# A change to a kernel

A Trainium2 kernel in raw Bass. Each change is traced through the code before it is run; then its result is given, and at the end why.

## The inputs

From the reference program:

~~~python
kernel_name = 'mk_metaformer_d2_conv_nhwc768_r4_f30307'
~~~

The reference program's inputs, by name, type and shape:

~~~text
x: float32 [4, 32, 32, 192]
L0_conv_qkv_w: float32 [576, 192]
L0_conv_qkv_b: float32 [576]
L0_conv_proj_w: float32 [192, 192]
L0_conv_proj_b: float32 [192]
L0_conv_rel_pos_h: float32 [63, 16]
L0_conv_rel_pos_w: float32 [63, 16]
L0_ffn_gate_w: float32 [8, 192]
L0_ffn_gate_bank: float32 [8, 192, 384]
L0_ffn_up_bank: float32 [8, 192, 384]
L0_ffn_down_bank: float32 [8, 384, 192]
L1_conv_qkv_w: float32 [576, 192]
L1_conv_qkv_b: float32 [576]
L1_conv_proj_w: float32 [192, 192]
L1_conv_proj_b: float32 [192]
L1_conv_rel_pos_h: float32 [63, 16]
L1_conv_rel_pos_w: float32 [63, 16]
L1_ffn_ln1_g: float32 [192]
L1_ffn_ln1_b: float32 [192]
L1_ffn_in_w: float32 [576, 192]
L1_ffn_in_b: float32 [576]
L1_ffn_out_w: float32 [192, 192]
L1_ffn_out_b: float32 [192]
L1_ffn_mlp_w1: float32 [192, 768]
L1_ffn_mlp_b1: float32 [768]
L1_ffn_mlp_w2: float32 [768, 192]
L1_ffn_mlp_b2: float32 [192]
L1_ffn_ln2_g: float32 [192]
L1_ffn_ln2_b: float32 [192]
L1_ffn_gate_w: float32 [4, 192]
L1_ffn_gate_b: float32 [4]
L1_ffn_exp_w1: float32 [4, 192, 768]
L1_ffn_exp_b1: float32 [4, 768]
L1_ffn_exp_w2: float32 [4, 768, 192]
L1_ffn_exp_b2: float32 [4, 192]
~~~

## The kernel

This version passes the check below. Parts that the changes do not touch are left out, as marked.

~~~python
from contextlib import ExitStack
import numpy as np
import concourse.bass as bass
from concourse import mybir
F32 = mybir.dt.float32
F16 = mybir.dt.float16
U32 = mybir.dt.uint32
ALU = mybir.AluOpType
ACT = mybir.ActivationFunctionType
AX = mybir.AxisListType
B, SIDE, C, NH, HD = 4, 32, 192, 12, 16
L = SIDE * SIDE
T = B * L
P = 128
TILES = T // P
CHUNK = 512
C0, C1 = P, C - P
GROUPS = 3
GH = NH // GROUPS
GW = GH * HD
KT = L // P
QSIDE = SIDE // 2
# ... lines 23 to 25 left out
HALF, HALVES = C // 2, 2 * B
R_REL = 0
R_QK = 64
R_MAX = 96
R_LOW = 97
R_END = R_LOW + HD
QUARTERS = 4
def ts(i, n):
    return bass.ts(i, n)
class Pool:
# ... lines 36 to 39 left out
    def __exit__(self, *what):
        if what[0] is None:
            nc, sems = self.nc, self.sems
            with nc.Block() as block:
                @block.sync
                def _(sp):
# ... lines 46 to 48 left out
    def sb(self, name, width, dt=F32, parts=P):
        return self.stack.enter_context(self.nc.sbuf_tensor(f"{self.name}_{name}", [parts, width], dt))
    def ps(self, name, width=CHUNK):
        return self.stack.enter_context(self.nc.psum_tensor(f"{self.name}_{name}", [P, width], F32))
    def sem(self, name):
        s = self.stack.enter_context(self.nc.semaphore(f"{self.name}_{name}"))
        self.sems.append(s)
        return s
# ... lines 57 to 63 left out
def layer_norm(nc, name, src, eps, stats, turned_to, ident, gain=None, shift=None, parts=None):
    with Pool(nc, name) as m:
        mean, mdiff, vsum, var, std, rstd = (m.sb(n, TILES) for n in ("mean", "mdiff", "vsum", "var", "std", "rstd"))
        s_chain, s_std = m.sem("chain"), m.sem("std")
        s_norm, s_turned, s_evac = m.sem("norm"), m.sem("turned"), m.sem("evac")
        s_hi, s_lo, s_f32 = m.sem("hi"), m.sem("lo"), m.sem("f32")
        nrm = [m.sb(f"nrm{u}", 4 * C) for u in range(2)]
# ... lines 71 to 73 left out
        with nc.Block() as block:
            @block.vector
            def _(dve):
# ... lines 77 to 103 left out
                if parts is not None:
                    xa_hi, xa_lo, xb = parts
# ... lines 106 to 113 left out
                    dve.wait_ge(s_lo, TILES // 2)
            @block.scalar
            def _(act):
                act.wait_ge(s_chain, VAR)
                act.activation(std[:, :], var[:, :], ACT.Sqrt).then_inc(s_std, 1)
                with act.Fori(0, TILES // 8) as it:
                    for u in range(2):
                        act.wait_ge(s_turned, it * 2 + (u + 3))
                        cols = ts(it * 2 + u, CHUNK)
                        for k, (tile, n) in enumerate(((t0[u], C0), (t1[u], C1))):
                            scale = 1.0 if gain is None else gain[0:n, k:k + 1]
                            bias = 0.0 if shift is None else shift[0:n, k:k + 1]
                            act.activation(turned_to[k][0:n, cols], tile[0:n, :], ACT.Identity,
                                           bias=bias, scale=scale).then_inc(s_f32, 1)
                            if parts is not None:
                                act.activation(parts[2 * k][0:n, cols], tile[0:n, :], ACT.Identity,
                                               bias=bias, scale=scale).then_inc(s_hi, 1)
                        act.wait_ge(s_f32, it * 4 + (2 * u + 2))
                        if parts is not None:
                            act.wait_ge(s_hi, it * 4 + (2 * u + 2))
                        act.sem_inc(s_evac, 2)
            @block.tensor
            def _(pe):
                pe.sem_inc(s_evac, 4)
                with pe.Fori(0, TILES // 8) as it:
                    for u in range(2):
                        pe.wait_ge(s_norm, it * 8 + (4 * u + 4))
                        pe.wait_ge(s_evac, it * 4 + (2 * u + 2))
                        for j in range(4):
                            pe.transpose(t0[u][:, j * P:(j + 1) * P], nrm[u][:, j * C:j * C + C0], ident)
# ... lines 144 to 150 stand in the diff
    CHUNKS = T // CHUNK
# ... lines 152 to 158 stand in the diff
    with Pool(nc, name) as m:
        if rel:
            sent = m.sb("sent", 4 * T, F16)
            rhi, rlo = ([[sent[:, (2 * i + k) * T:(2 * i + k + 1) * T], t[:, k * T:(k + 1) * T]] for k in range(2)]
                        for i, t in enumerate(spare))
            wide = sent[:, :].bitcast(F32)
        else:
            wide = m.sb("wide", 2 * TC * C)[:, :]
        room = [wide[:, k * TC * C:(k + 1) * TC * C] for k in range(2 + (2 * LAG if back else 0))]
        nrm, ring = room[0:2], [room[2 + 2 * r:4 + 2 * r] for r in range(LAG if back else 0)]
        high, low = m.sb("high", GROUPS * T, F16), m.sb("low", GROUPS * T, F16)
# ... lines 170 to 178 stand in the diff
            mean0, rstd0 = m.sb("mean0", TILES), m.sb("rstd0", TILES)
        t0, t1 = m.ps("t0"), m.ps("t1")
# ... lines 181 to 187 stand in the diff
        s_init, s_th, s_tabs = m.sem("init"), m.sem("th"), m.sem("tabs")
        s_add, s_inner, s_stats = m.sem("add"), m.sem("inner"), m.sem("stats")
# ... lines 190 to 196 stand in the diff
            tab = [m.sb(f"tab{k}", REACH, parts=GW) for k in range(2)]
            th = [m.sb(f"th{k}", REACH, F16) for k in range(2)]
# ... lines 199 to 209 stand in the diff
            return slice(b * NH + g * GH, b * NH + (g + 1) * GH)
        def store_qk(queue, b, g, s, done):
            for part, buf in enumerate((high, low)):
                queue.dma_start(scratch["qk"][s, heads_of(b, g), part, :, :],
                                buf[s * GW:(s + 1) * GW, g * T + b * L:g * T + (b + 1) * L]).then_inc(done, 16)
        def store_rel(queue, g, k, b, half, part, bufs):
            rows = scratch["rel"][k, heads_of(b, g), half, part]
            queue.dma_start(rows.rearrange("h r n -> r h n"),
                            bufs[k][g % 2][C1 * half:C1 * (half + 1), b * L:(b + 1) * L]
                            ).then_inc(kept["rel"][k][g], 16)
        with nc.Block() as block:
            @block.sync
            def _(sp):
                if load:
                    for b in range(B):
                        sp.dma_start(src[:, b * KT * C:(b + 1) * KT * C].rearrange("p (t f) -> p t f", t=KT),
                                     load["x"][b * L:(b + 1) * L, :].rearrange("(t p) f -> p t f", p=P)
                                     ).then_inc(s_x[b], 16)
                        if b == 0:
                            sp.dma_start(ident, load["ident"]).then_inc(s_ident, 16)
                sp.dma_start(raw_a[:, 0:2 * C], w["wqk"][0:C0, :]).then_inc(s_w, 16)
                sp.dma_start(raw_a[:, 2 * C:W], w["wv"][0:C0, :]).then_inc(s_w, 16)
                for half in range(2):
# ... lines 233 to 240 stand in the diff
                            sp.dma_start(raw[k][h * HD:(h + 1) * HD, :], w[key]).then_inc(s_tab, 16)
                    sp.dma_start(own[:, :], w["own"]).then_inc(s_tab, 16)
                for b in range(B):
                    for g in range(GROUPS):
                        sp.wait_ge(s_lo, (2 * b + 1) * GROUPS + g + 1)
                        for s in range(2 if rel else 1):
                            store_qk(sp, b, g, s, kept["qk"][g])
                if rel:
                    for g in range(GROUPS):
# ... lines 250 to 255 left out
            def _(pool):
                def gather(c):
                    if c >= LAG:
                        pool.wait_ge(s_add, 2 * TC * (c - LAG + 1))
                    for k in range(2):
                        for j in range(TC):
                            t = c * TC + j
                            pool.indirect_dma_start(
                                ring[c % LAG][k][:, j * C:(j + 1) * C], None, scratch["yd"][:, :],
                                bass.IndirectOffsetOnAxis(back["give"][:, k * TILES + t:k * TILES + t + 1], 0)
                                ).then_inc(back["sems"][c], 16)
                if back:
                    gather(0)
                pool.memset(bl[C1:P, :], 0.0).then_inc(s_zero, 1)
                pool.memset(ones[:, :], 1.0).then_inc(s_zero, 1)
# ... lines 271 to 273 left out
                if load:
                    pool.dma_start(load["ident16"], load["a"]["ident16"]).then_inc(s_const, 16)
                    pool.dma_start(load["iota"], load["a"]["iota"].broadcast_to([P, 8])).then_inc(s_const, 16)
                    for k, key in enumerate(("ln1_g", "ln1_b", "ln2_g", "ln2_b")):
                        pool.dma_start(load["cols"][:, 2 * k:2 * k + 1], load["a"][key][0:C0, :]).then_inc(s_const, 16)
                        pool.dma_start(load["cols"][0:C1, 2 * k + 1:2 * k + 2],
                                       load["a"][key][C0:C, :]).then_inc(s_const, 16)
# ... lines 281 to 284 left out
                if not rel:
                    for b in range(B):
                        for g in range(GROUPS):
                            pool.wait_ge(s_lo, (2 * b + 1) * GROUPS + g + 1)
                            store_qk(pool, b, g, 1, kept["keys"])
            @block.tensor
            def _(pe):
                def turn_over(c):
                    pe.wait_ge(s_norm, TC * (c + 1))
                    if c:
                        pe.wait_ge(s_xlo, 2 * c)
                    for j in range(TC):
                        pe.transpose(t0[:, j * P:(j + 1) * P], nrm[c % 2][:, j * C:j * C + C0], ident)
                        ins = pe.transpose(t1[0:C1, j * P:(j + 1) * P], nrm[c % 2][:, j * C + C0:(j + 1) * C], ident)
                    ins.then_inc(s_turned, 1)
                def turned(c, g):
                    cols, wide, n = slice(c * CHUNK, (c + 1) * CHUNK), slice(g * P, (g + 1) * P), c * GROUPS + g
                    if g == 0:
# ... lines 303 to 308 stand in the diff
                    pe.matmul(bank, ah[:, wide], xa_lo[:, cols], start=False, stop=False)
                    pe.matmul(bank, bh[:, wide], xb[:, cols], start=False, stop=False)
                    pe.matmul(bank, bl[:, wide], xb[:, cols], start=False, stop=False)
                    pe.matmul(bank, cl[:, wide], ones[:, :], start=False, stop=True).then_inc(s_qk, 1)
                def values(t):
                    if t >= 3:
                        pe.wait_ge(s_vt, t - 2)
                    bank, tokens = vp[t % 3][:, 0:C], slice(t * P, (t + 1) * P)
                    pe.matmul(bank, xa_hi[:, tokens], ah[:, 2 * C:W], start=True, stop=False)
# ... lines 318 to 338 stand in the diff
                pe.wait_ge(s_zero, 5)
                pe.wait_ge(s_th, 3)
                pe.wait_ge(s_vt, TILES)
                pe.wait_ge(s_lo, CHUNKS * GROUPS)
                for g in range(GROUPS):
# ... lines 344 to 350 stand in the diff
                                pe.wait_ge(s_rlo, n - 7)
                            for j in range(4):
                                r = 4 * qq + j
                                reach = slice((SIDE - 1 - r) * GH, (2 * SIDE - 1 - r) * GH)
                                wh, wl = th[k][:, reach], tl[k][:, reach]
                                out = row_bank(rp[n % 8], k, j)
                                if k:
                                    both = column_of(by_x[g], r)
                                    pe.matmul(out, wh, both, start=True, stop=False)
# ... lines 360 to 366 left out
            def _(dve):
                half = stats[:, :].rearrange("p (t s) -> p s t", s=6)
                def spread(first, count, center, done):
                    s = slice(first, first + count)
                    dve.tensor_tensor(center[:, s], half[:, 1, s], half[:, 4, s], ALU.add).then_inc(s_mom, 1)
                    dve.tensor_tensor(mdiff[:, s], half[:, 1, s], half[:, 4, s], ALU.subtract).then_inc(s_mom, 1)
# ... lines 373 to 381 left out
                def settle(first, count, center, factor, done):
# ... lines 383 to 394 left out
                    dve.scalar_tensor_tensor(out=away[:, s], in0=center[:, s], scalar=-1.0, in1=factor[:, s],
                                             op0=ALU.mult, op1=ALU.mult).then_inc(s_rstd, 1)
                sets = 1 if hidden else 0
                def prepare(c):
                    if back:
                        dve.wait_ge(back["sems"][c], 16 * 2 * TC)
                        for k in range(2):
                            if k:
                                dve.wait_ge(s_add, 2 * TC * c + TC)
                            for j in range(TC):
                                t = TC * c + j
                                cols = slice(t * C, (t + 1) * C)
                                dve.scalar_tensor_tensor(out=src[:, cols], in0=ring[c % LAG][k][:, j * C:(j + 1) * C],
                                                         scalar=back["top"][:, k * TILES + t:k * TILES + t + 1],
                                                         in1=src[:, cols], op0=ALU.mult, op1=ALU.add).then_inc(s_add, 1)
                        dve.wait_ge(s_add, 2 * TC * (c + 1))
                    if TC * c % SET:
                        return
                    tiles = range(TC * c, TC * c + SET)
                    if load:
                        dve.wait_ge(s_x[c // 2], 16)
                    if hidden:
                        for t in tiles:
                            dve.tensor_scalar(src[:, ts(t, C)], hidden["x"][:, ts(t, C)], mean0[:, t:t + 1],
                                              rstd0[:, t:t + 1], ALU.subtract, ALU.mult).then_inc(s_inner, 1)
                        dve.wait_ge(s_inner, TC * c + SET)
                    for t in tiles:
                        dve.bn_stats(stats[:, ts(t, 6)], src[:, ts(t, C)]).then_inc(s_stats, 1)
                    dve.wait_ge(s_stats, TC * c + SET)
                    spread(TC * c, SET, mean, TC * c // SET + sets)
# ... lines 425 to 439 stand in the diff
                    if hidden:
                        dve.wait_ge(s_f32, 2 * c + 2)
                    upper, under = (t[:, cols] for t in hidden["turned"]) if hidden else (t0[:, :], t1[:, :])
                    dve.tensor_tensor(xa_lo[:, cols], upper, xa_hi[:, cols], ALU.subtract).then_inc(s_xlo, 1)
# ... lines 444 to 462 stand in the diff
                    spread(0, TILES, mean0, 0)
                    settle(0, TILES, mean0, rstd0, 0)
                    dve.wait_ge(s_rstd, 5)
                else:
                    if load:
                        prepare(0)
                dve.wait_ge(s_w, 7 * 16)
                for t in (raw_a, raw_b, raw_c):
                    dve.tensor_scalar(queries_of(t), queries_of(t), float(HD) ** -0.5, None, ALU.mult).then_inc(s_q, 1)
                if not load:
                    prepare(0)
                finish(0)
                dve.wait_ge(s_wh, 4)
                for n, (raws, tops, lows) in enumerate(((raw_a[:, :], ah[:, :], al[:, :]),
                                                        (raw_b[0:C1, :], bh[0:C1, :], bl[0:C1, :]),
# ... lines 478 to 492 stand in the diff
                            dims = [GW, 2 * SIDE - 1, GH]
                            dve.tensor_tensor(tab[k][:, :].rearrange("p (i h) -> p i h", h=GH),
                                              raw[k][:, :].unsqueeze(2).broadcast_to(dims),
                                              own[:, :].unsqueeze(1).broadcast_to(dims), ALU.mult).then_inc(s_init, 1)
                    if rel and c == 3:
                        dve.wait_ge(s_th, 2)
                        for k in range(2):
                            dve.tensor_tensor(tl[k][0:GW, :], tab[k][:, :], th[k][0:GW, :],
                                              ALU.subtract).then_inc(s_tabs, 1)
                if rel:
                    for n in range(GROUPS * 16):
                        u, k, qq = n // 16 % 2, n // 8 % 2, n % 8
                        dve.wait_ge(s_rhi, n + 1)
                        out_of, out, top = rel_views(rp[n % 8], rlo[k][u], rhi[k][u], k, qq)
                        dve.tensor_tensor(out, out_of, top, ALU.subtract).then_inc(s_rlo, 1)
                dve.wait_ge(s_vt, TILES)
            @block.scalar
            def _(act):
                sets = 1 if hidden else 0
                def root(first, count, done):
                    s = slice(first, first + count)
# ... lines 514 to 523 stand in the diff
                    for j in range(TC):
                        t = TC * c + j
                        act.activation(nrm[c % 2][:, j * C:(j + 1) * C], src[:, ts(t, C)], ACT.Identity,
                                       bias=away[:, t:t + 1], scale=rstd[:, t:t + 1]).then_inc(s_norm, 1)
                def high_parts(c):
                    cols = slice(c * CHUNK, (c + 1) * CHUNK)
                    act.wait_ge(s_turned, c + 1)
                    for k, (tile, n, out) in enumerate(((t0, C0, xa_hi), (t1, C1, xb))):
                        if hidden:
                            gain, shift = hidden["gain"][0:n, k:k + 1], hidden["shift"][0:n, k:k + 1]
                            act.activation(hidden["turned"][k][0:n, cols], tile[0:n, :], ACT.Identity, bias=shift,
                                           scale=gain).then_inc(s_f32, 1)
                            act.activation(out[0:n, cols], tile[0:n, :], ACT.Identity, bias=shift,
                                           scale=gain).then_inc(s_xhi, 1)
                        else:
                            act.activation(out[0:n, cols], tile[0:n, :], ACT.Identity).then_inc(s_xhi, 1)
                def high_of(c, g):
                    n = c * GROUPS + g
# ... lines 542 to 555 stand in the diff
                    root(0, SET, 0)
                act.wait_ge(s_q, 3)
                act.activation(ah[:, :], raw_a[:, :], ACT.Identity, scale=W_SCALE).then_inc(s_wh, 1)
                act.activation(bh[:, :], raw_b[:, :], ACT.Identity, scale=W_SCALE).then_inc(s_wh, 1)
# ... lines 560 to 576 stand in the diff
                            act.activation(th[k][0:GW, :], tab[k][:, :], ACT.Identity).then_inc(s_th, 1)
# ... lines 578 to 584 stand in the diff
                        if old_g >= 0:
                            act.wait_ge(s_rhi, old_g * 16 + 8 * old_k + 8)
                        if g == 2:
                            act.wait_ge(kept["rel"][k][0], 256 * (past + 1))
                        for qq in range(8):
                            n = g * 16 + 8 * k + qq
                            act.wait_ge(s_rel, n + 1)
                            out_of, out, _ = rel_views(rp[n % 8], rhi[k][g % 2], rhi[k][g % 2], k, qq)
                            act.activation(out, out_of, ACT.Identity).then_inc(s_rhi, 1)
                            if old_g >= 0:
                                store_rel(act, old_g, old_k, qq // 2, qq % 2, 0, rhi)
                act.wait_ge(s_rhi, GROUPS * 16)
# ... lines 597 to 609 left out
        src = bank[:, :].rearrange("p (b s m) -> p b s m", b=B, s=2)
# ... lines 611 to 613 left out
        src = bank[:, :].rearrange("p (j n y) -> p n y j", j=4, y=QSIDE)
# ... lines 615 to 617 left out
def attention(nc, name, vt, rel, scratch, hot, ident16, by_pool, res, wo, bo, stats=None, room=None, spots=None, spare=None,
              ctx=None, kept=None):
    with Pool(nc, name) as m:
# ... lines 621 to 632 left out
        halves = 2 if rel else 1
        RANK = 64 if rel else 3 * HD
# ... lines 635 to 647 left out
        bias = m.sb("bias", C)
# ... lines 649 to 661 left out
        s_ones = m.sem("ones")
# ... lines 663 to 675 left out
        def queries(h, version, first, count):
            at = (h * versions + version) * L + first
# ... lines 678 to 680 left out
        def load(sp, pair, u):
# ... lines 682 to 744 left out
        for step in range(1, KT + 1):
# ... lines 746 to 755 left out
        def use_bank(pe, pair, pos, item, u, skip=()):
# ... lines 757 to 776 left out
            else:
                n = item[1]
                h, qi, c = n % 2, n // 4, n // 2 % 2
                rows = slice(64 * h, 64 * h + RANK)
# ... lines 781 to 784 left out
        def score(pe, pair, u, h, kt, first=False):
# ... lines 786 to 793 left out
            for c, base in CHUNK_ROWS:
                rows = slice(0, R_END) if rel else slice(base, base + R_END - R_QK)
# ... lines 796 to 872 left out
        def project(pe):
            pe.wait_ge(s_pwl, 1)
            pe.wait_ge(s_e, PAIRS * 16)
            for i in range(TILES // 2):
# ... lines 877 to 885 left out
                for t in range(2 * i, 2 * i + 2):
                    out = bank[:, t % 2 * C:(t % 2 + 1) * C]
                    for j in range(2):
                        at = slice((j * B + b) * L + t % KT * P, (j * B + b) * L + (t % KT + 1) * P)
# ... lines 890 to 913 left out
        def low_last(engine, c):
            cols, at = slice(c * CHUNK, (c + 1) * CHUNK), slice((HALVES - 1) * L + c * CHUNK,
# ... lines 916 to 921 left out
        with nc.Block() as block:
            @block.sync
            def _(sp):
# ... lines 925 to 975 left out
            def _(pool):
# ... lines 977 to 1008 left out
            def _(pe):
# ... lines 1010 to 1025 left out
            def _(dve):
                projected(dve)
                for u in range(RING):
                    ones = vs[u][:, :].rearrange("p (k f) -> p k f", f=32)
# ... lines 1030 to 1113 left out
    def __init__(self, m, xt, w, experts, iota, bias=None, b2=None):
        self.xt, self.w, self.experts, self.bias, self.b2 = xt, w, experts, bias, b2
# ... lines 1116 to 1127 left out
        self.s_l, self.s_copy, self.s_turned = m.sem("logit"), m.sem("lcopy"), m.sem("lturned")
# ... lines 1129 to 1140 left out
        for t, src in zip(self.gw, (self.w[0:C0, :], self.w[C0:C, :])):
# ... lines 1142 to 1248 left out
W_SCALE = 64.0
def feed_forward(nc, name, parts, room, res, blocks, mt, w_up, w_down, ident, gate_bank=None, b_up=None, gate=None,
                 b_down=None, stats=None, final=None):
# ... lines 1252 to 1259 left out
    xa_hi, xa_lo, xb = parts
# ... lines 1261 to 1265 left out
        bl = [m.sb(f"bl{i}", hid, F16) for i in range(nm)]
# ... lines 1267 to 1278 left out
        s_wh, s_wl, s_b, s_zero = m.sem("wh"), m.sem("wl"), m.sem("b"), m.sem("zero")
# ... lines 1280 to 1472 left out
                def finish(chunk):
                    if final is not None:
                        cols = ts(chunk, 4 * C)
                        dve.tensor_tensor(res[:, cols], res[:, cols], final[0][:, cols], ALU.add).then_inc(s_fin, 1)
                    elif stats is not None:
                        for t in range(4):
                            tile = chunk * 4 + t
                            dve.bn_stats(stats[:, ts(tile, 6)], res[:, ts(tile, C)]).then_inc(s_fin, 1)
# ... lines 1481 to 1527 left out
SPAN = 256
I32 = mybir.dt.int32
def routed_experts(nc, name, res, rows, room, wide, stats, eps, ident, a, scratch, sent, back, experts, mt, w_gate,
# ... lines 1531 to 1533 left out
    SLOTS = BLOCKS * SPAN // P
    PAIR = 2 * TILES
# ... lines 1536 to 1539 left out
    RAW = 4 * bw + mt * C
    UNITS = 4
    xn, yd = scratch["xn"], scratch["yd"]
    with Pool(nc, name) as m:
        ah, al, bh, bl = ([m.sb(f"{n}{i}", hid, F16) for i in range(2)] for n in ("ah", "al", "bh", "bl"))
        dh, dl = (m.sb(n, experts * mt * C, F16) for n in ("dh", "dl"))
        spare = [wide[:, r * RAW:(r + 1) * RAW] for r in range(2)] + [m.sb(f"raw{r}", RAW)[:, :] for r in range(2)]
# ... lines 1547 to 1550 left out
        upper, ones = m.sb("upper", P, F16), m.sb("ones", P, F16)
# ... lines 1552 to 1554 left out
        mean, mdiff, vsum, var, std, rstd = (m.sb(n, TILES) for n in ("mean", "mdiff", "vsum", "var", "std", "rstd"))
# ... lines 1556 to 1564 left out
        take = m.sb("take", SLOTS, U32)
# ... lines 1566 to 1570 left out
        at = PAIR * SLOTS
        hh = [half[0][:, at + u * mt * SPAN:at + (u + 1) * mt * SPAN] for u in range(2)]
        hl = [half[0][:, at + (2 + u) * mt * SPAN:at + (3 + u) * mt * SPAN] for u in range(2)]
        at = (PAIR * SLOTS + 1) // 2
        fetched = [room[1][:, at + u * 2 * C:at + (u + 1) * 2 * C] for u in range(AHEAD)]
        done = [rows[:, at + u * 2 * C:at + (u + 1) * 2 * C] for u in range(AHEAD)]
        at = PAIR * P
        rest = wide[:, :].bitcast(F16)
        xhi, xlo, xb = ([rest[:, at + (2 * k + u) * SPAN:at + (2 * k + u + 1) * SPAN] for u in range(2)] for k in range(3))
        at = (at + 6 * SPAN) // 2
# ... lines 1581 to 1585 left out
        turned, units, sums = banks[0:2], banks[2:6], banks[6:8]
# ... lines 1587 to 1589 left out
        s_chain, s_std, s_norm, s_xn = m.sem("chain"), m.sem("std"), m.sem("norm"), m.sem("xn")
# ... lines 1591 to 1593 left out
        s_hi, s_lo, s_tr = m.sem("xhi"), m.sem("xlo"), m.sem("trans")
# ... lines 1595 to 1603 left out
        with nc.Block() as block:
            @block.sync
            def _(sp):
# ... lines 1607 to 1638 left out
            def _(pool):
# ... lines 1640 to 1662 left out
            def _(pe):
# ... lines 1664 to 1760 left out
            def _(act):
                def split_high(blk):
# ... lines 1763 to 1767 left out
                    act.activation(dh[:, blk * mt * C:(blk + 1) * mt * C], raw_d[r], ACT.Identity,
                                   scale=W_SCALE).then_inc(s_wh, 1)
# ... lines 1770 to 1802 left out
                for b in range(BLOCKS):
                    for k in range(mt):
# ... lines 1805 to 1808 left out
                        act.activation(s_buf[n % 2], units[n % UNITS][:, 0:SPAN], ACT.Silu,
                                       scale=1.0 / W_SCALE).then_inc(s_s, 1)
# ... lines 1811 to 1820 left out
            def _(dve):
# ... lines 1822 to 1951 left out
def turn(nc, name, src, parts, ident):
    xa_hi, xa_lo, xb = parts
    with Pool(nc, name) as m:
        t0 = [m.ps(f"t0{u}") for u in range(2)]
        t1 = [m.ps(f"t1{u}") for u in range(2)]
        s_t, s_hi, s_lo = m.sem("turned"), m.sem("hi"), m.sem("lo")
        with nc.Block() as block:
            @block.tensor
            def _(pe):
# ... lines 1961 to 1969 left out
            def _(act):
# ... lines 1971 to 1976 left out
            def _(dve):
# ... lines 1978 to 1983 left out
def build(nc, a, out, stop=99):
    with ExitStack() as ctx:
        def sb(name, width, dt=F32, parts=P):
            return ctx.enter_context(nc.sbuf_tensor(name, [parts, width], dt))
        x = sb("x", TILES * C)
        y = sb("y", TILES * C)
        vt = sb("vt", TILES * C)
        xt = [sb("xt0", T), sb("xt1", T)]
        ident, ident16 = sb("ident", P), sb("ident16", P, F16)
        iota, cols = sb("iota", 8), sb("cols", 8)
        stats = sb("stats", TILES * 6)
        scratch = {
            "qk": nc.dram_tensor("qk_parts", [2, B * NH, 2, HD, L], F16, kind="Internal").ap(),
            "rel": nc.dram_tensor("rel_parts", [2, B * NH, 2, 2, QSIDE, L], F16, kind="Internal").ap(),
            "o": nc.dram_tensor("o_sums", [B * NH // 2, P, CHUNK], F32, kind="Internal").ap(),
            "xn": nc.dram_tensor("normed_rows", [T, C], F32, kind="Internal").ap(),
# ... lines 2000 to 2003 left out
        sent = {k: [ctx.enter_context(nc.semaphore(f"{k}{r}_by_pool")) for r in range(n)] for k, n in (("fetch", 3), ("back", T // CHUNK))}
        back = {"top": sb("top", 2 * TILES), "give": sb("give", 2 * TILES, U32), "sems": sent["back"]}
        kept = {"past": 0, "qk": [ctx.enter_context(nc.semaphore(f"qk{g}_stored")) for g in range(GROUPS)],
                "keys": ctx.enter_context(nc.semaphore("keys_stored")),
                "const": ctx.enter_context(nc.semaphore("const_by_pool")),
                "rel": [[ctx.enter_context(nc.semaphore(f"rel{k}{g}_stored")) for g in range(GROUPS)] for k in range(2)]}
        idn = ident[:, :]
        def thirds(tile):
            wide = tile[:, :].bitcast(F16)
            return [wide[:, T * k:T * (k + 1)] for k in range(3)]
        parts = thirds(vt)
        hidden = [t[:, :].bitcast(F16) for t in xt]
        room = [t[:, 0:T].bitcast(F16) for t in (xt[0], xt[1], y)]
# ... lines 2017 to 2033 stand in the diff
                      hidden={"x": x, "gain": cols[:, 0:2], "shift": cols[:, 2:4], "turned": [t[:, :] for t in xt]})
        stages.append(hidden_qkv)
        stages.append(lambda: attention(nc, "f1att", vt, False, scratch, None, ident16[:, :], by_pool, y, a["f1_wo"], a["f1_bo"],
                                        ctx=[t[0:HALF, :] for t in hidden], kept=kept))
        stages.append(lambda: turn(nc, "f1turn", y, parts, idn))
        stages.append(lambda: feed_forward(nc, "mlp", parts, hidden, y, 1, 6, a["mlp_w1"], a["mlp_w2"], idn, b_up=a["mlp_b1"], b_down=a["mlp_b2"], stats=stats))
        stages.append(lambda: layer_norm(nc, "xm", y, 1e-5, stats, xt, idn, gain=cols[:, 4:6], shift=cols[:, 6:8],
                                         parts=parts))
        stages.append(lambda: feed_forward(nc, "moe", parts, hidden, y, 4, 6, a["exp_w1"], a["exp_w2"], idn, b_up=a["exp_b1"],
                                           gate=dict(xt=xt, w=a["f1_gate"], experts=4, iota=iota[:, :], bias=a["f1_gate_b"],
                                                     b2=a["exp_b2"]), final=(x, out)))
        for s in stages[:stop]:
            s()
def _attn(inputs, l, qkv_w, qkv_b, proj_w, proj_b):
    w, bias = np.asarray(inputs[qkv_w]), np.asarray(inputs[qkv_b])
    q, k, v = w[0:C], w[C:2 * C], w[2 * C:]
    bq, bk = bias[0:C], bias[C:2 * C]
# ... lines 2051 to 2060 stand in the diff
def host_arrays(inputs):
    i = {k: np.asarray(v) for k, v in inputs.items()}
    a = {"x": i["x"].reshape(B, 2, QSIDE, 2, QSIDE, C).transpose(0, 1, 3, 2, 4, 5).reshape(T, C)}
    for l, n in (("c0", "L0_conv"), ("c1", "L1_conv")):
        a.update(_attn(i, l, f"{n}_qkv_w", f"{n}_qkv_b", f"{n}_proj_w", f"{n}_proj_b"))
        a[f"{l}_rel_h"] = i[f"{n}_rel_pos_h"][::-1].T
        a[f"{l}_rel_w"] = i[f"{n}_rel_pos_w"][::-1].T
    a.update(_attn(i, "f1", "L1_ffn_in_w", "L1_ffn_in_b", "L1_ffn_out_w", "L1_ffn_out_b"))
    wide = lambda w: w.transpose(1, 0, 2).reshape(C, -1)
# ... lines 2070 to 2110 left out
~~~

## The check

Each version is built for the chip and then run in the instruction-level simulator with its race detector on. The run must end, and the outputs must be finite and agree with the reference within bounds. A version can fail by a data race, a semaphore race, a deadlock, NaN or inf, wrong values, a read of memory that it has not written, or a refusal by the build. The simulator fills memory that was never written with NaN and refuses most reads of bytes that still belong to an earlier tile.

## Change 1, to the kernel above

~~~diff
--- before.py
+++ after.py
@@ -144,7 +144,7 @@
                             ins = pe.transpose(t1[u][0:C1, j * P:(j + 1) * P],
                                                nrm[u][:, j * C + C0:(j + 1) * C], ident)
                         ins.then_inc(s_turned, 1)
-def front(nc, name, src, eps, stats, parts, ident, vt, w, scratch, kept, spare=None, load=None, back=None, hidden=None):
+def front(nc, name, src, eps, stats, parts, ident, vt, w, scratch, kept, by_x=None, spare=None, load=None, back=None, hidden=None):
     rel = "rel_h" in w
     xa_hi, xa_lo, xb = parts
     W = 3 * C
@@ -152,7 +152,6 @@
     TC = CHUNK // P
     REACH = (2 * SIDE - 1) * GH
     SET = TC if back else 2 * TC
-    by_act = load is None
     LAG = 4
     past = kept["past"]
     kept["past"] += 1
@@ -170,9 +169,8 @@
         raw_a, raw_b = m.sb("rawa", W), m.sb("rawb", W)
         ah, al = m.sb("ah", W, F16), m.sb("al", W, F16)
         bh, bl = m.sb("bh", W, F16), m.sb("bl", W, F16)
-        raw_c, ch, cl = m.sb("rawc", 2 * C, parts=64), m.sb("ch", 2 * C, F16, parts=64), m.sb("cl", 2 * C, F16, parts=64)
+        raw_c, ch, cl = m.sb("rawc", W, parts=64), m.sb("ch", W, F16, parts=64), m.sb("cl", W, F16, parts=64)
         ones = m.sb("ones", CHUNK, F16, parts=64)
-        bv = m.sb("bv", C)
         mean, mdiff, vsum, var, std, rstd, away = (m.sb(n, TILES) for n in
                                                    ("mean", "mdiff", "vsum", "var", "std", "rstd", "away"))
         if hidden:
@@ -181,7 +179,7 @@
         qp = [m.ps(f"qp{u}") for u in range(3)]
         vp = [m.ps(f"vp{u}") for u in range(3)]
         rp = qp + vp + [t0, t1]
-        s_zero, s_w, s_b, s_tab = m.sem("zero"), m.sem("w"), m.sem("b"), m.sem("tab")
+        s_zero, s_w, s_tab = m.sem("zero"), m.sem("w"), m.sem("tab")
         s_ident, s_const = m.sem("ident"), kept["const"]
         s_x = [m.sem(f"x{b}") for b in range(B)]
         s_q, s_wh, s_wl, s_bias = m.sem("q"), m.sem("wh"), m.sem("wl"), m.sem("bias")
@@ -190,7 +188,7 @@
         s_mom, s_var, s_std, s_rstd = m.sem("mom"), m.sem("var"), m.sem("std"), m.sem("rstd")
         s_norm, s_turned, s_f32, s_xhi, s_xlo = (m.sem(n) for n in ("norm", "turned", "f32", "xhi", "xlo"))
         s_qk, s_hi, s_lo, s_v, s_vt = (m.sem(n) for n in ("qk", "hi", "lo", "v", "vt"))
-        s_byx = m.sem("byx")
+        s_byh, s_byl = m.sem("byh"), m.sem("byl")
         s_rel, s_rhi, s_rlo = m.sem("rel"), m.sem("rhi"), m.sem("rlo")
         if rel:
             raw = [m.sb(f"raw{k}", 2 * SIDE - 1, parts=GW) for k in range(2)]
@@ -199,11 +197,16 @@
             tl = [m.sb(f"tl{k}", REACH, F16) for k in range(2)]
             own = m.sb("own", GH, parts=GW)
         vt4 = vt[:, :].rearrange("p (a k f) -> p a k f", a=PAIRS, k=KT)
-        by_x = parts
         def by_columns(t, c):
             return t[:, c * CHUNK:(c + 1) * CHUNK].rearrange("p (s x y) -> p s x y", s=2, x=QSIDE)
         def by_rows(t, c, g):
-            return t[0:GW, at(c, g)].rearrange("p (s y x) -> p s x y", s=2, y=QSIDE)
+            return exchanged(t[0:GW, at(c, g)])
+        def exchanged(t):
+            return t.rearrange("p (s y x) -> p s x y", s=2, y=QSIDE)
+        def values_to(t):
+            return vt4[:, NH // 2 * (t // KT):NH // 2 * (t // KT + 1), t % KT, :]
+        def values_from(t):
+            return vp[t % 3][:, 0:C].rearrange("p (g f) -> p g f", f=2 * HD)
         def at(c, g):
             return slice(g * T + c * CHUNK, g * T + (c + 1) * CHUNK)
         def heads_of(b, g):
@@ -233,8 +236,7 @@
                     rows = slice(C1 * half, C1 * (half + 1))
                     sp.dma_start(raw_b[rows, 0:2 * C], w["wqk"][C0:C, :]).then_inc(s_w, 16)
                     sp.dma_start(raw_b[rows, 2 * C:W], w["wv"][C0:C, :]).then_inc(s_w, 16)
-                sp.dma_start(raw_c[:, :], w["bqk"]).then_inc(s_w, 16)
-                sp.dma_start(bv[:, :], w["bv"].broadcast_to([P, C])).then_inc(s_b, 16)
+                sp.dma_start(raw_c[:, :], w["bias"]).then_inc(s_w, 16)
                 if rel:
                     for k, key in enumerate(("rel_h", "rel_w")):
                         for h in range(GH):
@@ -303,6 +305,8 @@
                         pe.wait_ge(s_xlo, 2 * c + 2)
                     if n >= 3:
                         pe.wait_ge(s_lo, n - 2)
+                        if rel:
+                            pe.wait_ge(s_byh, n - 2)
                     bank = qp[n % 3][:, :]
                     pe.matmul(bank, ah[:, wide], xa_hi[:, cols], start=True, stop=False)
                     pe.matmul(bank, al[:, wide], xa_hi[:, cols], start=False, stop=False)
@@ -318,21 +322,24 @@
                     pe.matmul(bank, xa_hi[:, tokens], al[:, 2 * C:W], start=False, stop=False)
                     pe.matmul(bank, xa_lo[:, tokens], ah[:, 2 * C:W], start=False, stop=False)
                     pe.matmul(bank, xb[:, tokens], bh[:, 2 * C:W], start=False, stop=False)
-                    pe.matmul(bank, xb[:, tokens], bl[:, 2 * C:W], start=False, stop=True).then_inc(s_v, 1)
+                    pe.matmul(bank, xb[:, tokens], bl[:, 2 * C:W], start=False, stop=False)
+                    pe.matmul(bank, ones[:, 0:P], cl[:, 2 * C:W], start=False, stop=True).then_inc(s_v, 1)
                 if load:
                     pe.wait_ge(s_ident, 16)
-                for c in range(CHUNKS + 1):
-                    if c == 1:
+                for step in range(1, CHUNKS + 2):
+                    c = step - 2
+                    if c == 0:
                         pe.wait_ge(s_wl, 3)
                         pe.wait_ge(s_wh, 4)
                         pe.wait_ge(s_zero, 2)
-                    if c < CHUNKS:
-                        turn_over(c)
-                    if c:
+                    if c >= 0:
                         for g in range(GROUPS):
-                            turned(c - 1, g)
-                            values(TC * (c - 1) + g)
-                        values(TC * (c - 1) + GROUPS)
+                            turned(c, g)
+                            values(TC * c + g)
+                    if step <= CHUNKS:
+                        turn_over(step - 1)
+                    if c >= 0:
+                        values(TC * c + GROUPS)
                 if not rel:
                     return
                 pe.wait_ge(s_tabs, 2)
@@ -344,7 +351,8 @@
                     top, rest = high[:, g * T:(g + 1) * T], low[:, g * T:(g + 1) * T]
                     for k in range(2):
                         if k and g == 0:
-                            pe.wait_ge(s_byx, 2 * CHUNKS * GROUPS)
+                            pe.wait_ge(s_byh, CHUNKS * GROUPS)
+                            pe.wait_ge(s_byl, CHUNKS * GROUPS)
                         for qq in range(8):
                             n = g * 16 + 8 * k + qq
                             if n >= 8:
@@ -425,15 +433,6 @@
                 def finish(c):
                     if TC * c % SET == 0:
                         settle(TC * c, SET, mean, rstd, TC * c // SET + sets)
-                    if by_act:
-                        return
-                    dve.wait_ge(s_rstd, 5 * (TC * c // SET + sets + 1))
-                    if c >= 2:
-                        dve.wait_ge(s_turned, c - 1)
-                    for j in range(TC):
-                        t = TC * c + j
-                        dve.tensor_scalar(nrm[c % 2][:, j * C:(j + 1) * C], src[:, ts(t, C)], mean[:, t:t + 1],
-                                          rstd[:, t:t + 1], ALU.subtract, ALU.mult).then_inc(s_norm, 1)
                 def low_parts(c):
                     cols = slice(c * CHUNK, (c + 1) * CHUNK)
                     dve.wait_ge(s_xhi, 2 * c + 2)
@@ -444,19 +443,21 @@
                     dve.tensor_tensor(xb[C1:P, cols], under[0:C1, :], xb[0:C1, cols], ALU.subtract).then_inc(s_xlo, 1)
                 def take(c):
                     for j in range(TC):
-                        t = TC * c + j
-                        b, kt = t // KT, t % KT
                         if j < GROUPS:
                             n, cols = c * GROUPS + j, at(c, j)
                             dve.wait_ge(s_hi, n + 1)
+                            if rel:
+                                dve.wait_ge(s_byh, n + 1)
                             dve.scalar_tensor_tensor(out=low[:, cols], in0=qp[n % 3][:, :], scalar=1.0 / W_SCALE,
                                                      in1=high[:, cols], op0=ALU.mult, op1=ALU.subtract).then_inc(s_lo, 1)
-                        dve.wait_ge(s_v, t + 1)
-                        dve.scalar_tensor_tensor(out=vt4[:, NH // 2 * b:NH // 2 * (b + 1), kt, :],
-                                                 in0=vp[t % 3][:, 0:C].rearrange("p (g f) -> p g f", f=2 * HD),
-                                                 scalar=1.0 / W_SCALE,
-                                                 in1=bv[:, :].rearrange("p (g f) -> p g f", f=2 * HD),
-                                                 op0=ALU.mult, op1=ALU.add).then_inc(s_vt, 1)
+                        if not back:
+                            t = TC * c + j
+                            dve.wait_ge(s_v, t + 1)
+                            dve.tensor_scalar(values_to(t), values_from(t), 1.0 / W_SCALE, None, ALU.mult).then_inc(s_vt, 1)
+                        if rel and j:
+                            n = c * GROUPS + j - 1
+                            dve.wait_ge(s_lo, n + 1)
+                            dve.tensor_copy(by_columns(by_x[j - 1][GW:P, :], c), by_rows(low, c, j - 1)).then_inc(s_byl, 1)
                 def queries_of(t):
                     return t[:, 0:2 * C].rearrange("p (g s f) -> p g s f", g=GROUPS, s=2)[:, :, 0, :]
                 if hidden:
@@ -478,15 +479,15 @@
                                                         (raw_c[32:64, :], ch[32:64, :], cl[32:64, :]))):
                     dve.scalar_tensor_tensor(out=lows, in0=raws, scalar=W_SCALE, in1=tops, op0=ALU.mult,
                                              op1=ALU.subtract).then_inc(s_wl, 1)
-                dve.wait_ge(s_b, 16)
-                for c in range(CHUNKS + 1):
-                    if c < CHUNKS:
-                        low_parts(c)
-                    if c + 1 < CHUNKS:
-                        prepare(c + 1)
-                        finish(c + 1)
-                    if c:
-                        take(c - 1)
+                for step in range(1, CHUNKS + 2):
+                    c = step - 1
+                    if step > 1:
+                        take(step - 2)
+                    if step <= CHUNKS:
+                        low_parts(step - 1)
+                    if step < CHUNKS:
+                        prepare(step)
+                        finish(step)
                     if rel and c == 1:
                         dve.wait_ge(s_tab, 9 * 16)
                         for k in range(2):
@@ -514,10 +515,6 @@
                     act.wait_ge(s_var, done + 1)
                     act.activation(std[:, s], var[:, s], ACT.Sqrt).then_inc(s_std, 1)
                 def normalize(c):
-                    if TC * c % SET == 0:
-                        root(TC * c, SET, TC * c // SET + sets)
-                    if not by_act:
-                        return
                     act.wait_ge(s_rstd, 5 * (TC * c // SET + sets + 1))
                     if c >= 2:
                         act.wait_ge(s_turned, c - 1)
@@ -542,14 +539,9 @@
                     act.wait_ge(s_qk, n + 1)
                     act.activation(high[:, at(c, g)], qp[n % 3][:, :], ACT.Identity,
                                    scale=1.0 / W_SCALE).then_inc(s_hi, 1)
-                def by_column(c):
-                    act.wait_ge(s_v, TC * (c + 1))
-                    act.wait_ge(s_lo, GROUPS * (c + 1))
-                    act.wait_ge(s_hi, GROUPS * (c + 1))
-                    for g in range(GROUPS):
-                        for rows, buf in ((slice(0, GW), high), (slice(GW, P), low)):
-                            act.activation(by_columns(by_x[g][rows, :], c), by_rows(buf, c, g),
-                                           ACT.Identity).then_inc(s_byx, 1)
+                    if rel:
+                        act.activation(by_columns(by_x[g][0:GW, :], c), exchanged(qp[n % 3][0:GW, :]), ACT.Identity,
+                                       scale=1.0 / W_SCALE).then_inc(s_byh, 1)
                 if hidden:
                     root(0, TILES, 0)
                 if load:
@@ -560,17 +552,22 @@
                 act.activation(ch[:, :], raw_c[:, :], ACT.Identity, scale=W_SCALE).then_inc(s_wh, 1)
                 act.activation(cl[0:32, :], raw_c[0:32, :], ACT.Identity, scale=W_SCALE).then_inc(s_wh, 1)
                 if not load:
-                    normalize(0)
-                for c in range(CHUNKS + 1):
-                    if c < CHUNKS:
-                        high_parts(c)
-                    if rel and c > 1:
-                        by_column(c - 2)
-                    if c + 1 < CHUNKS:
-                        normalize(c + 1)
-                    if c:
+                    root(0, SET, sets)
+                for step in range(1, CHUNKS + 2):
+                    c = step - 2
+                    if c >= 0:
                         for g in range(GROUPS):
-                            high_of(c - 1, g)
+                            high_of(c, g)
+                    if step <= CHUNKS:
+                        normalize(step - 1)
+                        high_parts(step - 1)
+                    if c >= 0 and back:
+                        for t in range(TC * c, TC * (c + 1)):
+                            act.wait_ge(s_v, t + 1)
+                            act.activation(values_to(t), values_from(t), ACT.Identity,
+                                           scale=1.0 / W_SCALE).then_inc(s_vt, 1)
+                    if step < CHUNKS and TC * step % SET == 0:
+                        root(TC * step, SET, TC * step // SET + sets)
                     if rel and c == 2:
                         act.wait_ge(s_init, 2)
                         for k in range(2):
@@ -578,7 +575,6 @@
                         act.activation(th[1][GW:P, :], tab[1][:, :], ACT.Identity).then_inc(s_th, 1)
                 if not rel:
                     return
-                by_column(CHUNKS - 1)
                 for g in range(GROUPS):
                     for k in range(2):
                         old_g, old_k = (g, 0) if k else (g - 1, 1)
@@ -2017,17 +2013,18 @@
         stages = []
         first = {"x": a["x"], "ident": a["ident"], "a": a, "ident16": ident16[:, :], "iota": iota[:, :], "cols": cols}
         def conv(l, load=None, back=None):
-            w = {k: a[f"{l}_{k}"] for k in ("wqk", "bqk", "wv", "bv", "rel_h", "rel_w")}
+            w = {k: a[f"{l}_{k}"] for k in ("wqk", "wv", "bias", "rel_h", "rel_w")}
             w["own"] = a["own"]
-            stages.append(lambda: front(nc, l + "qkv", x, 1e-6, stats, thirds(y), idn, vt, w, scratch, kept, spare=hidden,
-                                        load=load, back=back))
+            halves = [t[:, k * T:(k + 1) * T] for t in hidden for k in range(2)]
+            stages.append(lambda: front(nc, l + "qkv", x, 1e-6, stats, halves[0:3], idn, vt, w, scratch, kept,
+                                        by_x=thirds(y), spare=hidden, load=load, back=back))
             stages.append(lambda: attention(nc, l + "att", vt, True, scratch, a["hot"], ident16[:, :], by_pool, x, a[f"{l}_wo"],
                                             a[f"{l}_bo"], stats, room, a["spots"], spare=y[:, T:T + 2 * L], kept=kept))
         conv("c0", load=first)
         stages.append(lambda: routed_experts(nc, "f0", x, y, xt, vt, stats, 1e-5, idn, a, scratch, sent, back, 8, 3,
                                              a["f0_gate"], a["f0_bank"], a["f0_up"], a["f0_down"]))
         conv("c1", back=back)
-        w1 = {k: a[f"f1_{k}"] for k in ("wqk", "bqk", "wv", "bv")}
+        w1 = {k: a[f"f1_{k}"] for k in ("wqk", "wv", "bias")}
         def hidden_qkv():
             with nc.sbuf_tensor("f1_parts", [P, TILES * C], F32) as wide:
                 front(nc, "f1qkv", y, 1e-5, stats, thirds(wide), idn, vt, w1, scratch, kept,
@@ -2051,10 +2048,9 @@
     groups = [slice(GW * g, GW * (g + 1)) for g in range(GROUPS)]
     return {
         f"{l}_wqk": np.concatenate([np.concatenate([q[s], k[s]]) for s in groups]).T,
-        f"{l}_bqk": np.concatenate([np.pad(np.concatenate([np.concatenate([bq[s], bk[s]]) for s in groups])[None],
-                                           ((0, 31), (0, 0)))] * 2),
+        f"{l}_bias": np.concatenate([np.pad(np.concatenate([np.concatenate([bq[s], bk[s]]) for s in groups] +
+                                                           [bias[2 * C:]])[None], ((0, 31), (0, 0)))] * 2),
         f"{l}_wv": v.T,
-        f"{l}_bv": bias[2 * C:][None],
         f"{l}_wo": np.asarray(inputs[proj_w]).T,
         f"{l}_bo": np.asarray(inputs[proj_b])[None],
     }
~~~

### Trace

1. Hunks in order.
- `front` gains `by_x`. `by_act` goes.
- `raw_c, ch, cl` widen from 2C to W=576; `bv` goes.
- `s_b` and `s_byx` go; `s_byh` and `s_byl` come, so the semaphore count is unchanged.
- New helpers `exchanged`, `values_to`, `values_from`.
- SP loads `w["bias"]` into `raw_c`.
- PE: `turned` also waits on `s_byh`; `values` adds a bias matmul; the loop is reordered.
- DVE: `finish` loses its normalize; `take` scales only, skips values if `back`, and copies low columns.
- ACT: normalizes always, writes `by_x` high from PSUM, takes values if `back`; `root` moves.
- Build: `parts` become halves of xt0/xt1, `by_x` becomes thirds of y. Host: one `bias` array.

2. Bias arithmetic. The host row holds 3·128 q/k values plus 192 v values, 576 = W, padded to 32 rows and doubled to 64. `s_w` still gets 2+4+1=7 DMAs, matching `7 * 16`. ACT writes `ch` and `cl[0:32]`; DVE writes `cl[32:64]` from `raw_c[32:64]` and `ch[32:64]`, both in quadrant 1. Row 0 gives the high part of 64·bias, row 32 the remainder, other rows zero. `ones[:, 0:P]` is K=64 by M=128 and `cl[:, 2 * C:W]` is K=64 by N=192, so the shapes agree. The queries' scale touches only columns 0:384. The evacuation by 1/64 gives v plus bias. PE waits `s_wl` 3, `s_wh` 4 and `s_zero` 2 at c=0, before the first use. Correct.

3. Is there SBUF room? Per partition, persistent: x, y, vt 73728; xt 32768; ident 512, ident16 256, iota 32, cols 32, stats 768, top and give 512: 108608. The conv front: sent 32768; high and low 49152; rawa, rawb 4608; four f16 weights 4608; raw_c 2304; ch, cl 2304; ones 1024; seven statistics 896; raw 504; tab, th, tl 4032; own 16: 102216. The total is 210824 bytes against about 208 KiB (the Trainium skill's SBUF page), leaving about 2,000. Growth is 768+768-768=768. The hidden front adds about 95.9 KB to the base including `f1_parts`, which is smaller. It fits, unless unseen allocations exceed the margin.

4. Can the new loops deadlock? Take step s, c=s-2. PE: turned/values(c) for g=0..2, `turn_over(s-1)`, values(4c+3). ACT: high_of(c), normalize(s-1), high_parts(s-1), values if back, root(4s). DVE: take(c), low_parts(s-1), prepare(s), finish(s).
Step 1: ACT normalize(0) needs `s_rstd` 5 (10 for hidden), from finish(0) before the loop. Its root(0) precedes the loop in every case, and in the load case it precedes `s_q`. PE transposes, ACT `s_turned` 1, DVE `s_xhi` 2. DVE finish(1) acts only for back, and ACT root(4) at the end of step 1 answers it.
Step 2: turned(0,0..2) fills qp0..2 without waits; values(0..2) likewise; turn_over(1) needs `s_norm` 8 and `s_xlo` 2, the latter given in DVE step 1. values(3) waits `s_vt` 1. With back, ACT reaches that after high_parts(1), which needs `s_turned` 2, already issued earlier on PE. Otherwise DVE take j=0 gives it.

5. Middle, step 5, c=3: turned(3,0) n=9 waits `s_lo` 7 and `s_byh` 7; take(2) in DVE step 4 gives 9. values(12..14) wait `s_vt` 10..12, all from chunk 2; values(15) waits 13, the first value of this chunk. DVE take j=3 waits `s_v` 16, which sits behind turn_over(4); that needs normalize(4), which needs the set for step 4, finished in DVE step 4. No circle. Last, step 9: no transposes or roots; take(7) and high_of(7) still run; closes.

6. Table code. DVE c=step-1, so c==1 is step 2 and c==3 step 4. ACT c=step-2, so c==2 is step 4. ACT waits `s_init` 2 from DVE step 2; DVE at the end of step 4 waits `s_th` 2. Before that, finish(4) needs root(16), which ACT issues before the tables. No cycle.

7. PSUM banks. Does ACT's second read of qp meet DVE's? In rel, DVE waits `s_hi` and `dve.wait_ge(s_byh, n + 1)` before reading. PE reuse waits both `s_lo` and `s_byh`. For vp one engine alone evacuates, with `s_vt` in order, and PE's t-2 is exactly the third-previous bank. t0/t1: turn_over(c) waits `s_xlo` 2c, behind `s_xhi`. The rel phase reuses all eight banks after `s_vt` 32 and `s_lo` 24; `s_lo` 24 implies `s_byh` 24, so bank 0 is free even before the later explicit wait.

8. Normalize for `load`. ACT reads src, away and rstd. The fifth `s_rstd` increment is the away write, and the old DVE path also waited a multiple of five. `s_x` reaches ACT through DVE statistics. nrm reuse waits `s_turned` c-1 at c>=2, so chunk c-2 is turned. `s_norm` is four per chunk.

9. Column copies. take j=1..3 copies g=0..2 after `s_lo` n+1; 8·3=24 meets `s_byl`. The input is low rows 0:64, the output by_x rows 64:128, one SBUF input. ACT fills rows 0:64 from PSUM with the scale and f16 rounding used for `high`, so high and low remain a matching pair. Each view holds 2·16·16=512 elements, and `exchanged` carries the old `by_rows` pattern. PE waits 24 and 24 before the first k=1.

10. Aliasing of the new `parts`. xa_hi, xa_lo are xt0's halves and xb is xt1's first, the same bytes as `rhi[0][1]`, `rhi[1][1]`, `rlo[0][1]`. Can g=1 overwrite live parts? ACT's first such write, n=16, waits `s_rel` 17, signalled by PE after all projection matmuls; MATMULs complete in program order. DVE's own reads of parts preceded `s_xlo`, which PE waited. DVE's rlo write waits `s_rhi`. Ordered. by_x is y, read by PE and written by nothing else here; hidden passes no by_x, and every use is under `rel`.

11. Conv c1 after routed experts: parts now fall on xt and by_x on y. Waits that drain xt and y DMAs are left out. by_x writes to y come later than the old parts writes there, and the parts writes follow gather(0) through `back["sems"]`. In conv c0 xt and y are untouched before. Old rel stores from xt lie behind attention, whose waits are left out too.

12. Weighing: no fault found. The riskiest new access is the reuse of xt0/xt1 as parts and later as rel staging, closed by `act.wait_ge(s_rel, n + 1)`. Residual risk is the margin of about 2,000 bytes and unseen DMA waits. A pass is expected.

Verdict before the run: it passes the check (chance of passing: 84 in 100).

### Result

The version passed the check. It also gave the right result on a Trainium2 chip.

## Why change 1 passed

A near version failed with a data race:

~~~text
PsumBankConflict: PSUM bank conflict (core 0): DVE READ(c0qkv_qp0) and the earlier Activation READ(c0qkv_qp0) both use PSUM bank 2, partitions 0-31, and nothing orders them: the earlier instruction is Activation instruction #13 and engine DVE is only synchronized with Activation instructions through #12.
Prior Instruction I-1660 : ACT Activation out=[dt.float16@y_set:[[12288, 64], [1, 512]]] in=[dt.float32@c0qkv_qp0_set:[[512, 64], [256, 2], [1, 16], [16, 16]], 0, 0.015625, 0] func=ActivationFunctionType.Identity  update:S[c0qkv_byh]++1
[cut]
~~~

From that version to this one:

~~~diff
--- before.py
+++ after.py
@@ -447,4 +447,6 @@
                             n, cols = c * GROUPS + j, at(c, j)
                             dve.wait_ge(s_hi, n + 1)
+                            if rel:
+                                dve.wait_ge(s_byh, n + 1)
                             dve.scalar_tensor_tensor(out=low[:, cols], in0=qp[n % 3][:, :], scalar=1.0 / W_SCALE,
                                                      in1=high[:, cols], op0=ALU.mult, op1=ALU.subtract).then_inc(s_lo, 1)
~~~

The easiest break is in `high_of`. ACT now reads `qp[n % 3]` twice: once into `high`, raising `s_hi`, then in rel through `exchanged(qp[n % 3][0:GW, :])`, raising `s_byh`. DVE reads the same bank in `take` with `in0=qp[n % 3][:, :]`. `s_hi` at n+1 reports only the first ACT read. `dve.wait_ge(s_byh, n + 1)` holds DVE until the second has finished too.

The near version lacks exactly that wait. Its message pairs a DVE read of `c0qkv_qp0` with the Activation read I-1660, which updates `c0qkv_byh`. DVE is synchronized only through Activation instruction #12, and the read is #13. Both are reads and no data would change hands, but the Trainium skill's PSUM page counts read against read by two engines in one bank and quadrant as a collision. The message enforces the same rule.

Reuse by PE is closed separately: `pe.wait_ge(s_lo, n - 2)` and, in rel, `pe.wait_ge(s_byh, n - 2)`. In the old code the column copy read `high` and `low` in SBUF, so `s_hi` alone was enough for DVE's PSUM read. The full version also gave the right result on the chip; the near version on a chip is not run.

The trace in hindsight. The forecast was right. Step 7 decided it: it asks whether ACT's second read of qp meets DVE's and closes with `dve.wait_ge(s_byh, n + 1)`, the wait missing from the near version. Step 4's "without waits" holds only for bank reuse: at g == 0 `turned` still has `pe.wait_ge(s_xlo, 2 * c + 2)`, which DVE step 1 satisfies. Step 3 recounts to 108608 + 102216 = 210824 bytes, leaving about 2,000, and step 10's aliases match `halves` and `rhi`/`rlo`. Step 12 ranks the xt reuse as riskiest, while the near run shows that the qp read pair needed its own wait. Step 11 rested on left-out drains of xt and y, and step 3 on unseen allocations; the pass settles the space doubt and shows no race reported in the simulator over those buffers.

To carry over. When a change adds a second read of a PSUM bank on one engine, check that the other engine's access to that bank waits on the new read's own increment, or on one that implies it, even if both only read.
